# A change to a kernel

A Trainium2 kernel in raw Bass. Each change is traced through the code before it is run; then its result is given, and at the end why.

## The inputs

From the reference program:

~~~python
kernel_name = 'mk_flamingo_gated_d1_seqx_r4_252ca5'
~~~

The reference program's inputs, by name, type and shape:

~~~text
x: float32 [16, 100, 512]
ctx_2048: float32 [16, 361, 512]
g_xattn: float32 [1]
g_ffn: float32 [1]
L0_xattn_Wq: float32 [512, 512]
L0_xattn_Wk: float32 [512, 512]
L0_xattn_Wv: float32 [512, 512]
L0_ffn_router_w: float32 [8, 512]
L0_ffn_w_gate_up: float32 [8, 512, 2048]
L0_ffn_w_down: float32 [8, 1024, 512]
L0_ffn_shared_gate_up: float32 [512, 2048]
L0_ffn_shared_down: float32 [1024, 512]
~~~

## The kernel

This version passes the check below. Parts that the changes do not touch are left out, as marked.

~~~python
from contextlib import ExitStack
import concourse.bass as bass
from concourse import mybir
F32 = mybir.dt.float32
F32R = mybir.dt.float32r
F16 = mybir.dt.float16
I32 = mybir.dt.int32
U32 = mybir.dt.uint32
ALU = mybir.AluOpType
ACT = mybir.ActivationFunctionType
AX = mybir.AxisListType
MULT, ADD, SUB = ALU.mult, ALU.add, ALU.subtract
P = 128
# ... lines 14 to 23 stand in the diff
PV_SLOT = 4
OUT_SLOTS = (15, 27)
X1_SLOT = 13
PAIR = ((0, 0), (0, 1), (1, 0))
CT = 4
FQ = 256
KF = FQ // P
SLOTS = 2 * P
NT = SLOTS // P
ROUTE_V = 19
ROUTE_STEPS = 15
class Waits:
    def __init__(self, engine):
        self.engine, self.seen = engine, {}
    def wait_ge(self, sem, value):
        if value > self.seen.get(sem.name, 0):
            self.engine.wait_ge(sem, value)
            self.seen[sem.name] = value
class Kernel:
    pass
def carver(arena):
    offset = 0
    def carve(rows, shape, dt):
        nonlocal offset
        count = 1
        for n in shape:
            count *= n
        words = -(-count * mybir.dt.size(dt) // 4)
        view = arena[0:rows, offset:offset + words]
        offset += words
        assert offset <= arena.shape[1]
        if dt != arena.dtype:
            view = view.bitcast(dt)[:, 0:count]
        if len(shape) == 1:
            return view
        names = " ".join("abcd"[:len(shape)])
        return view.rearrange(f"p ({names}) -> p {names}", **dict(zip("abcd", shape)))
    return carve
def lay_out(k, nc, stack):
    def sem(name):
        return stack.enter_context(nc.semaphore(name))
    def sb(name, shape, dt, scope=stack):
        return scope.enter_context(nc.sbuf_tensor(name, shape, dt))
    k.bank = [stack.enter_context(nc.psum_tensor(f"bank{i}", [P, 512], F32)) for i in range(8)]
    N, B, D, KD, H = k.N, k.B, k.D, k.KD, k.H
    k.ident32 = sb("ident32", [P, P], F32)
    k.ident16 = sb("ident16", [P, P], F16)
    k.gates = sb("gates", [P, 2], F32)
    k.x_all = sb("x_all", [N, B, D], F32)
    k.ln_raw = sb("ln_raw", [N, B, 6], F32)
    k.ln_mv = sb("ln_mv", [N, B, 2], F32)
    k.ln_var = sb("ln_var", [N, B], F32)
# ... lines 76 to 82 stand in the diff
        def buf(name, shape, dt):
# ... lines 84 to 90 stand in the diff
        k.k_raw = carve(P, [k.NMT, D], F32)
        k.q_raw = carve(N, [D], F32)
        k.sumsq = [buf(f"sumsq{i}", [P, k.NMT + 1, H], F32) for i in range(2)]
        k.rms = [buf(f"rms{i}", [P, k.NMT + 1, H], F32) for i in range(2)]
        k.rms_tmp = buf("rms_tmp", [P, k.NMT + 1, H], F32)
        k.normed = [buf(f"normed{i}", [P, D], F32) for i in range(2)]
# ... lines 97 to 107 stand in the diff
    carve_r, carve = carver(arena_r), carver(arena)
    def late(name, shape, dt):
        return sb(name, shape, dt)
    k.w_raw = [carve(P, [PART], F32) for _ in range(2)]
    k.w_split = [[[carve_r(P, [PART], F32R) for _ in range(2)] for _ in range(3)]]
    k.xnT = [[carve_r(P, [KD, CW], F32R) for _ in range(2)] for _ in range(2)]
    k.wrT = [carve_r(P, [KD, P], F32R) for _ in range(2)]
    k.rows = [carve(P, [D], F32) for _ in range(4)]
    k.logitsT = carve(E, [CW], F32)
    k.logits = carve(N, [CT, E], F32)
# ... lines 118 to 131 left out
    k.before = carve(N, [N], F16)
    k.ones16 = carve(N, [N], F16)
    k.sweep_edges = carve(1, [MS], F32)
    k.sweeps_f = carve(1, [2], F32)
    k.sweeps = carve(1, [1], I32)
    k.none_fill = carve(P, [E * k.CAP // P], I32)
    k.list_ids = carve(P, [E, NT], I32)
    k.w_raw += [late(f"w_raw{i}", [P, PART], F32) for i in range(2, 4)]
    k.xnT += [[late(f"xnT_{p}{c}", [P, KD, CW], F32R) for p in ("hi", "lo")] for c in range(2, NCH)]
    k.w_split += [[[late(f"w{n}{s}_{p}", [P, PART], F32R) for p in ("hi", "lo")]
# ... lines 142 to 165 stand in the diff
        sem(n) for n in ("scored", "exped", "weighted", "outs_cleared", "outs_taken", "out_turned",
                         "finish_v", "x1_made"))
    k.moe_constants, k.router_zero, k.router_turned, k.router_high, k.router_low = (
        sem(n) for n in ("moe_constants", "router_zero", "router_turned", "router_high", "router_low"))
    k.rt_normal, k.rt_turned, k.rt_high, k.rt_low, k.rt_small = (
        sem(n) for n in ("rt_normal", "rt_turned", "rt_high", "rt_low", "rt_small"))
    k.logits_made, k.logits_copied, k.logits_turned, k.gate_tanh, k.ranked, k.xs_made = (
        sem(n) for n in ("logits_made", "logits_copied", "logits_turned", "gate_tanh", "ranked", "xs_made"))
    k.counts_made, k.sweeps_v = (sem(n) for n in ("counts_made", "sweeps_v"))
    k.shared_down, k.x2_made, k.y_cleared = (sem(n) for n in ("shared_down", "x2_made", "y_cleared"))
    k.first = sweep_semaphores(sem, "first", it0=16, u0=4)
    k.again = sweep_semaphores(sem, "again", it0=0, u0=0)
class Sweep:
    pass
def sweep_semaphores(sem, name, it0, u0):
    r = Sweep()
    r.name, r.it0, r.u0 = name, it0, u0
    r.w_in = [sem(f"{name}_w_in{i}") for i in range(4)]
    r.w_high, r.w_low = sem(f"{name}_w_high"), sem(f"{name}_w_low")
    r.gu, r.silu, r.mult = sem(f"{name}_gu"), sem(f"{name}_silu"), sem(f"{name}_mult")
    r.h_high, r.h_low, r.routed_down = (sem(f"{name}_{n}") for n in ("h_high", "h_low", "routed_down"))
    r.ids_in = sem(f"{name}_ids_in")
    r.rows_in = [sem(f"{name}_rows_in{i}") for i in range(4)]
    r.xt_turned, r.xt_high, r.xt_low = (sem(f"{name}_{n}") for n in ("xt_turned", "xt_high", "xt_low"))
    r.residual_in = [sem(f"{name}_residual_in{i}") for i in range(NT)]
    r.y_added = sem(f"{name}_y_added")
    r.y_out = [sem(f"{name}_y_out{i}") for i in range(NT)]
    return r
def windows(k, s):
    return [(it, s - 24 * it) for it in (s // 24 - 1, s // 24, s // 24 + 1) if -2 <= it < k.B]
def unit_at(k, s):
    return (s // 24, s % 24 // 3, s % 3) if 0 <= s < 24 * k.B else None
def turn_order(k):
# ... lines 199 to 205 stand in the diff
    return order, {name: n for n, name in enumerate(order)}
def bank_of_turn(k, name):
    return (k.turn_place[name] + 1) % 2
def projection_end(i):
    return (12 * i + 11) * 24 // 84
def taken_slot(i):
    return max(projection_end(i) + 1, PACK_SLOTS[0] + 1) if i == 1 else projection_end(i) + 1
# ... lines 213 to 232 stand in the diff
            if 0 <= it + 1 < k.B:
                for t in range(4):
                    for half in range(2):
                        if i == PACK_T_SLOTS[t][half]:
                            pe_turn_pack(k, PE, w, it + 1, t, half)
# ... lines 238 to 242 left out
                    if i == 3 * g + PV_SLOT:
                        pe_weighted_values(k, PE, w, it, g)
        if s == 354:
            pe_turn_router(k, PE, w)
# ... lines 247 to 284 stand in the diff
    t = i // 2
    rows, j, (a, c) = k.rows_of(t), m // 3, PAIR[m % 3]
# ... lines 287 to 296 stand in the diff
                w.wait_ge(k.v_copied, 3 * b_ + i_ // 2 + 1)
            else:
                w.wait_ge(k.squared, 4 * b_ + i_ // 2 + 1)
    product = PE.matmul(bank[0:rows, :], k.srcT[t % 2][a][:, j, 0:rows], weight, start=(m == 0), stop=(m == 11))
    if m == 11:
        product.then_inc(k.projected, 1)
def pe_turn_pack(k, PE, w, b, t, half):
    rows, pack = (P, k.k_pack[t]) if t < k.NMT else (k.N, k.q_pack)
# ... lines 305 to 308 left out
    wait_turn_bank(k, w, ("pack", b, t, half))
    pairs = k.H // 4
    psum = turned_pack(k, b, t, half)
    for a in range(pairs):
        pair = pairs * half + a
        turned = PE.transpose(psum[:, a, 0:rows], pack[0:rows, 2 * pair:2 * pair + 2, :].rearrange("p a c -> p (a c)"),
                              k.ident16[0:rows, 0:rows])
    turned.then_inc(k.pack_turned, 1)
def turned_pack(k, b, t, half):
    bank = k.bank[bank_of_turn(k, ("pack", b, t, half))]
# ... lines 319 to 328 left out
def pe_weighted_values(k, PE, w, b, g):
    n = 8 * b + g
    w.wait_ge(k.outs_cleared, 2)
# ... lines 332 to 341 left out
def pe_turn_outputs(k, PE, w, b, z):
    w.wait_ge(k.outs_taken, 8 * b + 4 * z + 4)
    wait_turn_bank(k, w, ("out", b, z))
    bank = k.bank[bank_of_turn(k, ("out", b, z))]
    for j in range(4):
        turned = PE.transpose(bank[0:k.N, P * j:P * j + P], k.outT[z][:, j, :], k.ident32[:])
    turned.then_inc(k.out_turned, 1)
def act_attention(k):
# ... lines 350 to 363 stand in the diff
        for it, i in windows(k, s):
            if it + 2 < k.B:
                for t in range(4):
                    if i == SRC_SLOTS[t] + 1:
# ... lines 368 to 386 left out
            act_router_high(k, A, w)
        if 355 <= s < 355 + ROUTE_STEPS:
            act_route(k, A, w, 0, s - 355)
        if 355 + ROUTE_STEPS <= s < 355 + ROUTE_STEPS + 2:
# ... lines 391 to 420 stand in the diff
    i = 2 * t + 1 if t < k.NMT else 6
    rows = k.rows_of(t)
    dst = k.k_raw[0:rows, t, :] if t < k.NMT else k.q_raw
    psum = projection_bank(k, b, i)[0:rows, :]
    n = 4 * b + t
    w.wait_ge(k.projected, 7 * b + i + 1)
    w.wait_ge(k.scaled, n - 3)
    A.activation(dst, psum, ACT.Copy).then_inc(k.raw_copied, 1)
    w.wait_ge(k.summed, n)
    A.activation(k.square[0:rows, :], psum, ACT.Square).then_inc(k.squared, 1)
def act_copy_values(k, A, w, b, t):
    m = k.rows_of(t)
    psum = projection_bank(k, b, 2 * t)[0:m, :].rearrange("p (h d) -> p h d", d=HD)
    w.wait_ge(k.projected, 7 * b + 2 * t + 1)
    w.wait_ge(k.weighted, 8 * (b - 2))
    A.activation(k.values[b % 3][0:m, t, :, 0:HD], psum, ACT.Copy).then_inc(k.v_copied, 1)
# ... lines 437 to 440 left out
def normed_view(k, t):
    return k.normed[t % 2][0:k.rows_of(t), :].rearrange("p (h d) -> p h d", d=HD)
def act_pack_high(k, A, w, b, t):
    rows, _, pack, (first, second), _ = pack_views(k, t)
    wide = pack[0:rows, :, first:second + HD].rearrange("p h (s d) -> p h s d", d=HD)[:, :, ::(second - first) // HD, :]
    w.wait_ge(k.scaled, 4 * b + t + 1)
    w.wait_ge(k.pack_turned, 8 * (b - 1) + 2 * t + 2)
    A.activation(wide, normed_view(k, t).unsqueeze(2).to_broadcast([rows, k.H, 2, HD]), ACT.Copy).then_inc(k.pack_high, 1)
def act_copy_pack(k, A, w, b, t, half):
    psum = turned_pack(k, b, t, half)
# ... lines 451 to 456 stand in the diff
        for z in range(2):
            rows = slice(k.HROW * z, k.HROW * z + k.HROW)
            copied = A.activation(k.qT[b % 2][rows, pairs, k.N * z:k.N * z + k.N].bitcast(F32),
                                  psum[rows, :, 0:k.N].bitcast(F32), ACT.Copy)
    copied.then_inc(k.kt_copied, 1)
def act_exp(k, A, w, s):
# ... lines 463 to 466 left out
    A.activation(k.probs[n % 2][:, t],
                 k.bank[4 + s % 2][:, 0:GH * k.N].rearrange("p (h n) -> p h n", h=GH),
                 ACT.Exp, scale=float(HD) ** -0.5).then_inc(k.exped, 1)
def act_take_outputs(k, A, w, b, g):
    z = g // 4
    w.wait_ge(k.weighted, 8 * b + g + 1)
    w.wait_ge(k.out_turned, 2 * b + z - 1)
    A.activation(k.outT[z][:, g % 4, :], k.bank[6 + g % 2][:, 0:k.N], ACT.Copy).then_inc(k.outs_taken, 1)
def dve_attention(k):
# ... lines 476 to 493 stand in the diff
                    if i == SRC_SLOTS[t] + 2:
                        dve_source_low(k, V, w, it + 2, t)
                if i == SRC_SLOTS[3] - 2:
                    dve_normalise_x(k, V, w, it + 2)
                for n in range(7):
                    if i == taken_slot(n) + 1:
# ... lines 500 to 510 stand in the diff
                        dve_scale(k, V, w, it + 1, t)
                    if it + 1 == 0 and i == PACK_SLOTS[t] + 2:
                        w.wait_ge(k.pack_high, t + 1)
                        pack_low(k, V, t).then_inc(k.pack_low_v, 1)
# ... lines 515 to 517 left out
        for c in range(4):
            dve_layer_norm(k, V, w, c, 1, s - 96 * (c + 1) - X1_SLOT)
# ... lines 520 to 524 left out
            dve_route(k, V, w, 0, s - 355)
        if 355 + ROUTE_STEPS <= s < 355 + ROUTE_STEPS + 2:
            dve_part_low(k, k.first, V, w, s - 355 - ROUTE_STEPS)
    return w
# ... lines 529 to 591 stand in the diff
    else:
        w.wait_ge(k.pack_low_v, n - 1)
    V.tensor_tensor(normed_view(k, t), src[0:rows].rearrange("p (h d) -> p h d", d=HD),
                    k.rms[b % 2][0:rows, t, :].unsqueeze(2).to_broadcast([rows, k.H, HD]), MULT).then_inc(k.scaled, 1)
def pack_low(k, engine, t):
    rows, _, pack, (first, _), low = pack_views(k, t)
    return engine.tensor_tensor(pack[0:rows, :, low:low + HD], normed_view(k, t), pack[0:rows, :, first:first + HD], SUB)
def dve_finish(k, V, w, b, z, step):
# ... lines 600 to 612 stand in the diff
        w.wait_ge(k.gates_ready, 1)
        w.wait_ge(k.finish_v, 2 * n + 2)
        V.scalar_tensor_tensor(out=xb, in0=o, scalar=k.gates[0:k.N, 0:1], in1=xb, op0=MULT, op1=ADD).then_inc(k.x1_made, 1)
def pool_attention(k):
    G, w = k.G, Waits(k.G)
    G.memset(k.ident32[:], 0.0).then_inc(k.ident32_made, 1)
# ... lines 619 to 661 stand in the diff
    if place < 2:
        w.wait_ge(k.squared, 4 * k.B)
        return
    c, i = divmod(place - 3, 7)
# ... lines 666 to 675 left out
def pe_turn_router(k, PE, w):
    bank = route_bank(k, 0)
    w.wait_ge(k.router_in, 16)
    wait_route_bank(k, w, 0)
    for j in range(k.KD):
        turned = PE.transpose(bank[:, P * j:P * j + k.E], k.rows[0][0:k.E, P * j:P * j + P], k.ident32[0:k.E, 0:k.E])
    turned.then_inc(k.router_turned, 1)
    w.wait_ge(k.moe_constants, k.n_moe_constants)
def act_router_high(k, A, w):
    w.wait_ge(k.router_turned, 1)
    w.wait_ge(k.router_zero, 2)
    A.activation(k.wrT[0][:, :, 0:k.E], turned_rows(k, route_bank(k, 0), k.E), ACT.Copy).then_inc(k.router_high, 1)
def dve_router_zero(k, V, w):
    w.wait_ge(k.projected, 7 * k.B)
    w.wait_ge(k.moe_constants, k.n_moe_constants)
    for t in k.wrT:
        V.tensor_copy(t[:], k.rows[1][:].rearrange("p (k c) -> p k c", k=k.KD)).then_inc(k.router_zero, 1)
def dve_router_low(k, V, w):
    w.wait_ge(k.router_high, 1)
    V.tensor_tensor(k.wrT[1][:, :, 0:k.E], turned_rows(k, route_bank(k, 0), k.E),
                    k.wrT[0][:, :, 0:k.E].bitcast(F32), SUB).then_inc(k.router_low, 1)
def pe_route(k, PE, w, c, step):
    place = 1 + 7 * c
    j = step - 1
    if 0 <= j < CT:
        w.wait_ge(k.rt_normal, CT * c + j + 1)
        wait_route_bank(k, w, place + j)
        bank = route_bank(k, place + j)
        for i in range(k.KD):
            turned = PE.transpose(bank[:, P * i:P * i + k.N], k.rows[j][0:k.N, P * i:P * i + P],
                                  k.ident32[0:k.N, 0:k.N])
        turned.then_inc(k.rt_turned, 1)
    if step == CT + 3:
        bank = route_bank(k, place + CT)
# ... lines 710 to 717 left out
    if step == CT + 4:
        bank = route_bank(k, place + CT + 1)
        w.wait_ge(k.logits_copied, c + 1)
        wait_route_bank(k, w, place + CT + 1)
        for i in range(CT):
            turned = PE.transpose(bank[0:k.N, k.E * i:k.E * i + k.E], k.logitsT[:, k.N * i:k.N * i + k.N],
                                  k.ident32[0:k.E, 0:k.E])
        turned.then_inc(k.logits_turned, 1)
    if step == CT + 7:
        bank = route_bank(k, place + CT + 2)
# ... lines 728 to 736 left out
def act_route(k, A, w, c, step):
    place = 1 + 7 * c
    j = step - 2
    if 0 <= j < CT:
        w.wait_ge(k.rt_turned, CT * c + j + 1)
        A.activation(k.xnT[c][0][:, :, k.N * j:k.N * j + k.N], turned_rows(k, route_bank(k, place + j), k.N),
                     ACT.Copy).then_inc(k.rt_high, 1)
    if step == CT + 3:
        w.wait_ge(k.logits_made, c + 1)
        w.wait_ge(k.logits_turned, c)
        A.activation(k.logitsT[:], route_bank(k, place + CT)[0:k.E, 0:k.CW], ACT.Copy).then_inc(k.logits_copied, 1)
    if step == CT + 5:
        w.wait_ge(k.rt_small, ROUTE_V * c + 5)
        A.activation(k.gate[:], k.top[:, :, 0], ACT.Tanh, scale=0.5).then_inc(k.gate_tanh, 1)
def dve_route(k, V, w, c, step):
    b0 = CT * c
    before = ROUTE_V * c
# ... lines 754 to 760 stand in the diff
        V.tensor_scalar(k.rows[step][0:k.N, :], k.x_all[:, b, :], k.ln_mv[:, b, 0:1], k.ln_rstd[:, b:b + 1],
                        SUB, MULT).then_inc(k.rt_normal, 1)
    j = step - 3
    if 0 <= j < CT:
        high, low = (t[:, :, k.N * j:k.N * j + k.N] for t in k.xnT[c])
        w.wait_ge(k.rt_high, CT * c + j + 1)
        V.tensor_tensor(low, turned_rows(k, route_bank(k, place + j), k.N), high.bitcast(F32),
                        SUB).then_inc(k.rt_low, 1)
    if step == CT + 5:
# ... lines 770 to 772 left out
        w.wait_ge(k.rt_small, before + 1)
        for i in range(CT):
            V.max(k.top[:, i, :], k.logits[:, i, :]).then_inc(k.rt_small, 1)
    if step == CT + 6:
        w.wait_ge(k.rt_small, before + 5)
# ... lines 778 to 780 left out
        V.tensor_scalar(k.gate[:], k.gate[:], 0.5, 0.5, MULT, ADD).then_inc(k.rt_small, 1)
        w.wait_ge(k.rt_small, before + 9)
        V.tensor_copy(k.expert[:], k.top_index[:, :, 0]).then_inc(k.rt_small, 1)
        w.wait_ge(k.rt_small, before + 10)
        V.tensor_tensor(k.gate_rstd[:], k.gate[:], k.ln_rstd[:, b0:b0 + CT], MULT).then_inc(k.rt_small, 1)
        w.wait_ge(k.rt_small, before + 11)
        V.tensor_tensor(k.onehot[:], k.columns[:].unsqueeze(1).to_broadcast([k.N, CT, k.E]),
                        k.expert[:].unsqueeze(2).to_broadcast([k.N, CT, k.E]), ALU.is_equal).then_inc(k.rt_small, 1)
    for j in range(CT):
        if step == CT + 7 + j // 2:
            b = b0 + j
            w.wait_ge(k.rt_small, before + 12)
            w.wait_ge(k.rt_turned, CT * c + j + 1)
            V.tensor_scalar(k.rows[j][0:k.N, :], k.x_all[:, b, :], k.ln_mv[:, b, 0:1], k.gate_rstd[:, j:j + 1],
                            SUB, MULT).then_inc(k.xs_made, 1)
    if step == CT + 9:
        w.wait_ge(k.rt_small, before + 13)
        V.tensor_reduce(k.chunk_count[:], k.onehot[:].rearrange("n j e -> n e j"), AX.X, ADD).then_inc(k.rt_small, 1)
        w.wait_ge(k.ranked, c + 1)
        V.tensor_tensor(k.place[:], route_bank(k, place + CT + 2)[0:k.N, 0:CT * k.E]
                        .rearrange("n (j e) -> n j e", j=CT),
                        k.list_base[:].unsqueeze(1).to_broadcast([k.N, CT, k.E]), ADD).then_inc(k.rt_small, 1)
        w.wait_ge(k.rt_small, before + 14)
        V.tensor_tensor(k.counted[:, (c + 1) % 2, :], k.chunk_count[:], k.counted[:, c % 2, :],
                        ADD).then_inc(k.rt_small, 1)
        w.wait_ge(k.rt_small, before + 15)
        V.tensor_tensor(k.place[:], k.place[:], k.onehot[:], MULT).then_inc(k.rt_small, 1)
    if step == CT + 10:
        w.wait_ge(k.rt_small, before + 17)
        V.tensor_reduce(k.slot_f[:], k.place[:], AX.X, ADD).then_inc(k.rt_small, 1)
        w.wait_ge(k.rt_small, before + 18)
# ... lines 812 to 825 left out
def pool_moe_constants(k, G, w):
    w.wait_ge(k.projected, 7 * k.B)
    w.wait_ge(k.summed, 4 * k.B)
    w.wait_ge(k.scaled, 4 * k.B)
    G.iota(k.token_id[:], [[k.N, k.B]], base=0, channel_multiplier=1).then_inc(k.moe_constants, 1)
# ... lines 831 to 836 left out
    G.iota(k.none_fill[:], [[0, k.E * k.CAP // P]], base=k.T, channel_multiplier=0).then_inc(k.moe_constants, 1)
    G.memset(k.ones16[:], 1.0).then_inc(k.moe_constants, 1)
    G.memset(k.counted[:], 0.0).then_inc(k.moe_constants, 1)
    for t in k.rows:
        G.memset(t[:], 0.0).then_inc(k.moe_constants, 1)
    w.wait_ge(k.moe_constants, 7)
# ... lines 843 to 868 stand in the diff
    for part in range(2):
        sp_load_part(k, k.first, SP, w, part)
    w.wait_ge(k.moe_constants, k.n_moe_constants)
    SP.dma_start(k.rows[0][0:k.E, :], k.w_router).then_inc(k.router_in, 16)
    return w
def part_source(k, r, part):
    u, which = divmod(part, 3)
# ... lines 876 to 886 left out
def sp_load_part(k, r, SP, w, part):
    src = part_source(k, r, part)
    w.wait_ge(r.w_low, part - 3)
    SP.dma_start(k.w_raw[part % 4][:].rearrange("p (a c) -> p a c", a=src.shape[1]), src).then_inc(r.w_in[part % 4], 16)
# ... lines 891 to 895 left out
def act_part_high(k, r, A, w, part):
    u, which = divmod(part, 3)
    w.wait_ge(r.w_in[part % 4], 16 * (part // 4 + 1))
    if u >= 3:
        wait_unit_used(k, r, w, u - 3)
    A.activation(k.w_split[u % 3][which][0][:], k.w_raw[part % 4][:], ACT.Copy).then_inc(r.w_high, 1)
def dve_part_low(k, r, V, w, part):
    u, which = divmod(part, 3)
    high, low = k.w_split[u % 3][which]
    w.wait_ge(r.w_high, part + 1)
    V.tensor_tensor(low[:], k.w_raw[part % 4][:], high[:].bitcast(F32), SUB).then_inc(r.w_low, 1)
def product_bank(r, it, j, which):
    return which if it < r.it0 else 2 * j + which
def pe_gate_up(k, r, PE, w, it, u, j, which, xs, width):
    bank = k.bank[product_bank(r, it, j, which)]
    weight = [t[:].rearrange("p (k f) -> p k f", k=k.KD) for t in k.w_split[u % 3][which]]
    w.wait_ge(r.w_low, 3 * u + which + 1)
# ... lines 913 to 922 left out
def act_silu(k, r, A, w, it, j, width):
    w.wait_ge(r.gu, 4 * it + 2 * j + 1)
    w.wait_ge(r.h_low, 2 * it + j - 1)
    A.activation(k.hidden[j][:, 0:width], k.bank[product_bank(r, it, j, 0)][:, 0:width], ACT.Silu).then_inc(r.silu, 1)
def act_h_high(k, r, A, w, it, j, width):
# ... lines 928 to 932 left out
    A.activation(k.hT[it % 2][0][:, j, 0:width], k.hidden[j][:, 0:width], ACT.Copy).then_inc(r.h_high, 1)
def dve_mult(k, r, V, w, it, j, width):
# ... lines 935 to 937 left out
    V.tensor_tensor(h, k.bank[product_bank(r, it, j, 1)][:, 0:width], h, MULT).then_inc(r.mult, 1)
def dve_h_low(k, r, V, w, it, j, width):
    w.wait_ge(r.h_high, 2 * it + j + 1)
    V.tensor_tensor(k.hT[it % 2][1][:, j, 0:width], k.hidden[j][:, 0:width],
                    k.hT[it % 2][0][:, j, 0:width].bitcast(F32), SUB).then_inc(r.h_low, 1)
def pe_down(k, r, PE, w, it, u, r0, rows, bank, first, last):
    weight = [t[:].rearrange("p (k n) -> p k n", k=KF) for t in k.w_split[u % 3][2]]
    w.wait_ge(r.w_low, 3 * u + 3)
# ... lines 946 to 963 left out
def pe_shared(k, PE, w):
    r = k.first
    w.wait_ge(k.finish_v, 4 * k.B)
    for it in range(16):
# ... lines 968 to 991 left out
        for chunk, step in route_at(point + j):
            pe_route(k, PE, w, chunk, step)
def act_shared(k, A, w):
    r = k.first
    w.wait_ge(k.x1_made, 2 * k.B)
    for it in range(16):
# ... lines 998 to 1008 left out
        for part in shared_splits(it):
# ... lines 1010 to 1015 left out
def act_shared_out(k, A, w, it, point):
    q, c = divmod(it, 4)
    for j in range(CT):
        for chunk, step in route_at(point + j):
            act_route(k, A, w, chunk, step)
    if q == k.NQ - 1:
        w.wait_ge(k.x2_made, 4 * it + 4)
        A.dma_start(k.x2_rows[k.CW * c:k.CW * c + k.CW, :].rearrange("(b n) d -> n b d", n=k.N),
                    k.x_all[:, CT * c:CT * c + CT, :]).then_inc(k.x2_out, 16)
def dve_shared(k, V, w):
    r = k.first
    w.wait_ge(k.x1_made, 2 * k.B)
    for it in range(16):
# ... lines 1029 to 1039 left out
        for part in shared_splits(it):
# ... lines 1041 to 1046 left out
def dve_shared_add(k, V, w, it, point):
    for j in range(CT):
        b = CT * (it % 4) + j
        for chunk, step in route_at(point + j):
# ... lines 1051 to 1054 left out
        V.scalar_tensor_tensor(out=k.x_all[:, b, :], in0=k.bank[4 + j][0:k.N, :], scalar=k.gates[0:k.N, 1:2],
                               in1=k.x_all[:, b, :], op0=MULT, op1=ADD).then_inc(k.x2_made, 1)
def dve_count_sweeps(k, V, w):
# ... lines 1058 to 1062 left out
    V.tensor_reduce(k.sweeps_f[:, 1:2], k.sweep_edges[:], AX.X, ADD).then_inc(k.sweeps_v, 1)
    w.wait_ge(k.sweeps_v, 3)
    V.tensor_copy(k.sweeps[:], k.sweeps_f[:, 1:2]).then_inc(k.sweeps_v, 1)
def pool_shared(k, G, w):
    r = k.first
    w.wait_ge(k.x1_made, 2 * k.B)
# ... lines 1069 to 1071 left out
        for chunk, step in route_at(point):
            pool_route(k, G, w, chunk, step)
    pool_gather(k, r, G, w, 0)
def sp_shared(k, SP, w):
    w.wait_ge(k.x1_made, 2 * k.B)
    for part in range(2, n_parts(k, k.first)):
# ... lines 1078 to 1080 left out
def pe_turn_rows(k, r, PE, w, e, i):
# ... lines 1082 to 1089 left out
    bank = k.bank[turned_bank(e, i)]
    for j in range(k.KD):
        turned = PE.transpose(bank[:, P * j:P * j + P], k.rows[n % 4][:, P * j:P * j + P], k.ident32[:])
    turned.then_inc(r.xt_turned, 1)
def act_rows_high(k, r, A, w, e, i):
# ... lines 1095 to 1100 left out
    A.activation(k.xnT[e % 2][0][:, :, P * i:P * i + P], turned_rows(k, k.bank[turned_bank(e, i)], P),
                 ACT.Copy).then_inc(r.xt_high, 1)
def dve_rows_low(k, r, V, w, e, i):
    high, low = (t[:, :, P * i:P * i + P] for t in k.xnT[e % 2])
    w.wait_ge(r.xt_high, NT * e + i + 1)
    V.tensor_tensor(low, turned_rows(k, k.bank[turned_bank(e, i)], P), high.bitcast(F32), SUB).then_inc(r.xt_low, 1)
def act_load_ids(k, r, A, w, index):
    if r is k.first:
        w.wait_ge(k.table_out, 16 * k.B)
# ... lines 1110 to 1206 left out
def dve_add_residual(k, r, V, w, e):
    for i in range(NT):
        w.wait_ge(r.routed_down, NT * (4 * e + 3) + i + 1)
        w.wait_ge(r.residual_in[i], 16 * (e + 1))
        V.scalar_tensor_tensor(out=k.y_rows[i][:], in0=k.bank[4 + NT * (e % 2) + i][:], scalar=k.gates[:, 1:2],
                               in1=k.y_rows[i][:], op0=MULT, op1=ADD).then_inc(r.y_added, 1)
def pool_routed(k, r, G, w):
    for e in range(k.E):
        if e + 1 < k.E:
            pool_gather(k, r, G, w, e + 1)
        if e:
            pool_scatter(k, r, G, w, e - 1)
        pool_gather_residual(k, r, G, w, e)
# ... lines 1220 to 1234 stand in the diff
    k.rows_of = lambda t: min(P, k.M - P * t) if t < k.NMT else k.N
    k.first_slot, k.last_slot = -55, 24 * k.B + 18
    k.turn_names, k.turn_place = turn_order(k)
    k.n_constants, k.n_moe_constants = 3 + 2 + 4 + 2, 12
    k.E, k.F = w_down.shape[0], w_down.shape[1]
    k.T, k.NCH, k.CW, k.NQ = k.B * k.N, k.B // CT, CT * k.N, k.F // FQ
    k.MAX_SWEEPS = -(-k.T // SLOTS)
    k.CAP = k.MAX_SWEEPS * SLOTS
    k.gated_rows = nc.dram_tensor("gated_rows", (k.T, k.D), F32).ap()
# ... lines 1244 to 1246 left out
    stack = ExitStack()
# ... lines 1248 to 1279 left out
    for part in range(n_parts(k, r)):
# ... lines 1281 to 1288 left out
    for part in range(3):
# ... lines 1290 to 1294 left out
    for part in range(3):
# ... lines 1296 to 1309 left out
_INS = ["x", "ctx_2048", "g_xattn", "g_ffn", "L0_xattn_Wq", "L0_xattn_Wk", "L0_xattn_Wv",
        "L0_ffn_router_w", "L0_ffn_w_gate_up", "L0_ffn_w_down", "L0_ffn_shared_gate_up",
        "L0_ffn_shared_down"]
def kernel(**inputs):
    import numpy as np
    import concourse.bacc as bacc
# ... lines 1316 to 1323 stand in the diff
    build_program(nc, *args, out)
    result = run_bass_kernel_spmd(nc, [arrays], core_ids=[0])
    return result.results[0]["out"]
~~~

## The check

Each version is built for the chip and then run in the instruction-level simulator with its race detector on. The run must end, and the outputs must be finite and agree with the reference within bounds. A version can fail by a data race, a semaphore race, a deadlock, NaN or inf, wrong values, a read of memory that it has not written, or a refusal by the build. The simulator fills memory that was never written with NaN and refuses most reads of bytes that still belong to an earlier tile. The race detector takes semaphore waits and drains, with what follows from them, as order. Queue order serves between TensorE's matmuls and transposes, except in the row-tile case below; on another engine it does not order a compute instruction's write after an earlier compute instruction's read, whatever the distance. It also counts as data races, when nothing orders them, two engines on one PSUM bank and 32-partition quadrant, reads included; two matmuls from different row tiles of one tiling mode into one bank and quadrant; and two Pool instructions in which different Q7 cores both read or both write the same 16 partitions, the cores being counted from each operand's start partition. A wait on an engine's compute instruction covers its earlier compute instructions. Most reads of SBUF or PSUM bytes last written under another tensor's name are refused, padding included.

## Change 1, to the kernel above

~~~diff
--- before.py
+++ after.py
@@ -14,10 +14,13 @@
 LN_EPS = 1e-5
 RMS_EPS = 1e-6
 RSQRT_MAGIC = 0x5F3759DF
-RSQRT_STEPS = 13
+RSQRT_STEPS = 10
+LN_EVENTS = 2 * 4 + 1 + RSQRT_STEPS
+RMS_EVENTS = 1 + RSQRT_STEPS
 HD = 16
 GH = 4
 SRC_SLOTS = (-3, 0, 9, 17)
+WEIGHT_SLOTS = (-55, -49, -46)
 RMS_SLOT = 25
 PACK_SLOTS = (8, 10, 12, 15)
 PACK_T_SLOTS = ((11, 12), (13, 14), (15, 16), (18, 20))
@@ -76,7 +79,7 @@
     k.ln_rstd = sb("ln_rstd", [N, B], F32)
     k.ln_tmp = sb("ln_tmp", [N, B], F32)
     arena_r = sb("arena_f32r", [P, 2 * 3 * KD * D + 2 * 2 * KD * P + 32], F32R)
-    arena = sb("arena_f32", [P, (5 + 1 + 1 + k.NMT + 1) * D], F32)
+    arena = sb("arena_f32", [P, 2 * KD * k.M + (1 + 1 + k.NMT + 1) * D], F32)
     carve_r, carve = carver(arena_r), carver(arena)
     scope = ExitStack()
     with scope:
@@ -84,7 +87,7 @@
             return sb(name, shape, dt, scope)
         k.wqT = [carve_r(P, [KD, D], F32R) for _ in range(2)]
         k.wkvT = [carve_r(P, [KD, 2, D], F32R) for _ in range(2)]
-        k.raw = [carve(P, [D], F32) for _ in range(5)]
+        k.ctx_raw = [carve(P, [KD, k.M], F32) for _ in range(2)]
         k.srcT = [[carve_r(P, [KD, P], F32R) for _ in range(2)] for _ in range(2)]
         k.xn = carve(N, [D], F32)
         k.square = carve(P, [D], F32)
@@ -97,11 +100,13 @@
         k.k_pack = [buf(f"k_pack{t}", [P, H, k.HROW], F16) for t in range(k.NMT)]
         k.q_pack = buf("q_pack", [N, H, k.HROW], F16)
         k.kT = [buf(f"kT{i}", [P, H // 2, k.NMT * P], F16) for i in range(2)]
+        k.w_stage = [t[:].rearrange("p a c -> p (a c)").bitcast(F32)[:, 0:KD * D]
+                     .rearrange("p (k d) -> p k d", k=KD) for t in k.kT]
         k.qT = [buf(f"qT{i}", [P, H // 2, 2 * N], F16) for i in range(2)]
         k.values = [buf(f"values{i}", [P, k.NMT, H, HD + 1], F32) for i in range(3)]
         k.probs = [buf(f"probs{i}", [P, k.NMT, GH, N], F32) for i in range(2)]
         k.outT = [buf(f"outT{i}", [P, 4, N], F32) for i in range(2)]
-        k.heads_out = buf("heads_out", [N, H, HD], F32)
+        k.heads_out = buf("heads_out", [N, H // 2, HD], F32)
         k.inv_sum = buf("inv_sum", [N, H], F32)
     E, CW, NCH, MS = k.E, k.CW, k.NCH, k.MAX_SWEEPS
     PART = KD * FQ
@@ -142,24 +147,25 @@
                    for n in ("gate", "up", "down")] for s in range(1, 3)]
     k.hT = [[late("hT_hi0", [P, KF, CW], F32R), late("hT_lo0", [P, KF, CW], F32R)],
             [late("hT_hi1", [P, KF, CW], F32R), carve_r(P, [KF, CW], F32R)]]
-    k.hidden = [carve(P, [CW], F32), late("hidden1", [P, CW], F32)]
+    k.hidden = [carve(P, [CW], F32) for _ in range(2)]
     k.y_rows = [late(f"y_rows{i}", [P, D], F32) for i in range(NT)]
     lay_out_semaphores(k, sem)
 def lay_out_semaphores(k, sem):
     k.x_in = [sem(f"x_in{i}") for i in range(4)]
-    k.raw_in = [sem(f"raw_in{i}") for i in range(5)]
+    k.ctx_in = [sem(f"ctx_in{i}") for i in range(2)]
+    k.weights_in = [sem(f"weights_in{i}") for i in range(4)]
     k.gates_in, k.router_in, k.lists_cleared, k.table_out, k.x2_out = (
         sem(n) for n in ("gates_in", "router_in", "lists_cleared", "table_out", "x2_out"))
     k.rows_out = [sem(f"rows_out{i}") for i in range(4)]
     k.gates_ready, k.ident32_made, k.ident16_made, k.constants_made = (
         sem(n) for n in ("gates_ready", "ident32_made", "ident16_made", "constants_made"))
-    k.w_turned, k.w_high, k.w_low = (sem(n) for n in ("w_turned", "w_high", "w_low"))
-    k.ln_v, k.ln_p, k.xn_made = (sem(n) for n in ("ln_v", "ln_p", "xn_made"))
+    k.w_high, k.w_low = (sem(n) for n in ("w_high", "w_low"))
+    k.ln_v, k.xn_made = (sem(n) for n in ("ln_v", "xn_made"))
     k.src_turned, k.src_high, k.src_low, k.projected = (
         sem(n) for n in ("src_turned", "src_high", "src_low", "projected"))
     k.v_copied, k.raw_copied, k.squared, k.summed = (
         sem(n) for n in ("v_copied", "raw_copied", "squared", "summed"))
-    k.rms_v, k.rms_p, k.scaled = (sem(n) for n in ("rms_v", "rms_p", "scaled"))
+    k.rms_v, k.scaled = (sem(n) for n in ("rms_v", "scaled"))
     k.pack_high, k.pack_low_v, k.pack_low_p, k.pack_turned, k.kt_copied = (
         sem(n) for n in ("pack_high", "pack_low_v", "pack_low_p", "pack_turned", "kt_copied"))
     k.scored, k.exped, k.weighted, k.outs_cleared, k.outs_taken, k.out_turned, k.finish_v, k.x1_made = (
@@ -199,7 +205,7 @@
     order = []
     for s in range(k.first_slot, k.last_slot):
         for it, i in windows(k, s):
-            order += [("src", it + 2, t) for t in range(4) if it + 2 < k.B and i == SRC_SLOTS[t]]
+            order += [("src", it + 2)] if it + 2 < k.B and i == SRC_SLOTS[3] else []
             order += [("pack", it + 1, t, half) for t in range(4) for half in range(2)
                       if 0 <= it + 1 < k.B and i == PACK_T_SLOTS[t][half]]
             order += [("out", it, z) for z in range(2) if it >= 0 and i == OUT_SLOTS[z]]
@@ -213,20 +219,14 @@
 def pe_attention(k):
     PE, w = k.PE, Waits(k.PE)
     w.wait_ge(k.ident32_made, 2)
-    for n in range(8):
-        pe_turn_weight(k, PE, w, n)
-    w.wait_ge(k.w_low, 8)
     w.wait_ge(k.ident16_made, 1)
     for s in range(k.first_slot, k.last_slot):
         if unit_at(k, s + 1):
             pe_scores(k, PE, w, s + 1)
-        if -55 <= s < -51:
-            pe_turn_weight(k, PE, w, 8 + s + 55)
         for it, i in windows(k, s):
             if it + 2 < k.B:
-                for t in range(4):
-                    if i == SRC_SLOTS[t]:
-                        pe_turn_source(k, PE, w, it + 2, t)
+                if i == SRC_SLOTS[3]:
+                    pe_turn_source(k, PE, w, it + 2)
                 for n in range(84):
                     if n * 24 // 84 == i:
                         pe_project(k, PE, w, it + 2, n)
@@ -247,38 +247,22 @@
         if 355 <= s < 355 + ROUTE_STEPS:
             pe_route(k, PE, w, 0, s - 355)
     return w
-def weight_bank(n):
-    return (0, 2, 3, 4, 5, 6)[n % 6] if n < 8 else 4 + n - 8
-def pe_turn_weight(k, PE, w, n):
-    w.wait_ge(k.raw_in[n % 5], 16 * (n // 5 + 1))
-    w.wait_ge(k.w_low, n - 5)
-    for j in range(k.KD):
-        turned = PE.transpose(k.bank[weight_bank(n)][:, P * j:P * j + P], k.raw[n % 5][:, P * j:P * j + P],
-                              k.ident32[:])
-    turned.then_inc(k.w_turned, 1)
 def wait_turn_bank(k, w, name):
     place = k.turn_place[name]
     if place >= 2:
         kind, *at = k.turn_names[place - 2]
         if kind == "src":
-            w.wait_ge(k.src_low, 4 * at[0] + at[1] + 1)
+            w.wait_ge(k.src_low, 4 * at[0] + 4)
         elif kind == "out":
             w.wait_ge(k.finish_v, 4 * at[0] + 2 * at[1] + 2)
         else:
             w.wait_ge(k.kt_copied, 8 * at[0] + 2 * at[1] + at[2] + 1)
-def pe_turn_source(k, PE, w, b, t):
-    rows = k.rows_of(t)
-    if t < k.NMT:
-        n = 12 + k.NMT * b + t
-        src = k.raw[n % 5][0:rows, :]
-        w.wait_ge(k.raw_in[n % 5], 16 * (n // 5 + 1))
-    else:
-        src = k.xn
-        w.wait_ge(k.xn_made, b + 1)
-    wait_turn_bank(k, w, ("src", b, t))
-    bank = k.bank[bank_of_turn(k, ("src", b, t))]
+def pe_turn_source(k, PE, w, b):
+    w.wait_ge(k.xn_made, b + 1)
+    wait_turn_bank(k, w, ("src", b))
+    bank = k.bank[bank_of_turn(k, ("src", b))]
     for j in range(k.KD):
-        turned = PE.transpose(bank[:, P * j:P * j + rows], src[:, P * j:P * j + P], k.ident32[0:rows, 0:rows])
+        turned = PE.transpose(bank[:, P * j:P * j + k.N], k.xn[:, P * j:P * j + P], k.ident32[0:k.N, 0:k.N])
     turned.then_inc(k.src_turned, 1)
 def pe_project(k, PE, w, b, n):
     i, m = divmod(n, 12)
@@ -287,10 +271,9 @@
     place = 7 * b + i
     bank = k.bank[2 + (place + 1) % 2]
     weight = k.wqT[c][:, j] if i == 6 else k.wkvT[c][:, j, 1 - i % 2, :]
+    w.wait_ge(k.w_low, 2 * (2 if i == 6 else i % 2) + j // 2 + 1)
     if m == 0:
         w.wait_ge(k.src_low, 4 * b + t + 1)
-        if i == 6:
-            w.wait_ge(k.w_low, 12)
         if place >= 2:
             b_, i_ = divmod(place - 2, 7)
             if i_ in (0, 2, 4):
@@ -350,14 +333,14 @@
     A, w = k.A, Waits(k.A)
     for i, g in enumerate((k.g_xattn, k.g_ffn)):
         A.dma_start(k.gates[:, i:i + 1], g.rearrange("(a n) -> a n", a=1).to_broadcast([P, 1])).then_inc(k.gates_in, 16)
-    for n in range(8):
-        act_weight_high(k, A, w, n)
-    w.wait_ge(k.constants_made, k.n_constants)
     for s in range(k.first_slot, k.last_slot):
+        if s in WEIGHT_SLOTS:
+            for n in range(2):
+                act_weight_high(k, A, w, 2 * WEIGHT_SLOTS.index(s) + n)
+        if s == -24:
+            w.wait_ge(k.constants_made, k.n_constants)
         if unit_at(k, s):
             act_exp(k, A, w, s)
-        if -54 <= s < -50:
-            act_weight_high(k, A, w, 8 + s + 54)
         if s == -24:
             w.wait_ge(k.gates_in, 32)
             A.activation(k.gates[:], k.gates[:], ACT.Tanh).then_inc(k.gates_ready, 1)
@@ -391,30 +374,31 @@
             act_part_high(k, k.first, A, w, s - 355 - ROUTE_STEPS)
     return w
 def weight_views(k, n):
-    bank = k.bank[weight_bank(n)]
-    kind, j = divmod(n, 4)
-    if kind == 2:
-        src = bank[:].rearrange("p (k c) -> p k c", k=k.KD)
-        return src, *(t[:, :, P * j:P * j + P] for t in k.wqT)
-    src = bank[:].rearrange("p (k c s) -> p k s c", k=k.KD, s=2)
-    c0 = k.D // 2 * kind + P // 2 * j
-    return src, *(t[:, :, :, c0:c0 + P // 2] for t in k.wkvT)
+    kind, half = divmod(n, 2)
+    j = slice(2 * half, 2 * half + 2)
+    split = [t[:, j, :] for t in k.wqT] if kind == 2 else [t[:, j, 1 - kind, :] for t in k.wkvT]
+    return k.w_stage[kind % 2][:, j, :], *split
 def act_weight_high(k, A, w, n):
     src, high, _ = weight_views(k, n)
-    w.wait_ge(k.w_turned, n + 1)
+    w.wait_ge(k.weights_in[n % 4], 16 * (n // 4 + 1))
     A.activation(high, src, ACT.Copy).then_inc(k.w_high, 1)
 def source_views(k, b, t):
     rows = k.rows_of(t)
-    bank = k.bank[bank_of_turn(k, ("src", b, t))]
-    psum = bank[:].rearrange("p (k r) -> p k r", k=k.KD)[:, :, 0:rows]
-    return psum, *(s[:, :, 0:rows] for s in k.srcT[t % 2])
+    if t < k.NMT:
+        src = k.ctx_raw[b % 2][:, :, P * t:P * t + rows]
+    else:
+        src = k.bank[bank_of_turn(k, ("src", b))][:].rearrange("p (k r) -> p k r", k=k.KD)[:, :, 0:rows]
+    return src, *(s[:, :, 0:rows] for s in k.srcT[t % 2])
 def act_source_high(k, A, w, b, t):
-    psum, high, _ = source_views(k, b, t)
+    src, high, _ = source_views(k, b, t)
     n = 4 * b + t
-    w.wait_ge(k.src_turned, n + 1)
+    if t < k.NMT:
+        w.wait_ge(k.ctx_in[b % 2], 16 * (b // 2 + 1))
+    else:
+        w.wait_ge(k.src_turned, b + 1)
     if n >= 2:
         w.wait_ge(k.projected, 7 * ((n - 2) // 4) + min(2 * ((n - 2) % 4) + 1, 6) + 1)
-    A.activation(high, psum, ACT.Copy).then_inc(k.src_high, 1)
+    A.activation(high, src, ACT.Copy).then_inc(k.src_high, 1)
 def projection_bank(k, b, i):
     return k.bank[2 + (7 * b + i + 1) % 2]
 def act_take_heads(k, A, w, b, t):
@@ -451,6 +435,7 @@
     pairs = slice(k.H // 4 * half, k.H // 4 * (half + 1))
     w.wait_ge(k.pack_turned, 8 * b + 2 * t + half + 1)
     w.wait_ge(k.scored, 24 * (b - 1))
+    w.wait_ge(k.w_low, 6)
     if t < k.NMT:
         copied = A.activation(k.kT[b % 2][:, pairs, P * t:P * t + P].bitcast(F32), psum.bitcast(F32), ACT.Copy)
     else:
@@ -476,18 +461,18 @@
     V, w = k.V, Waits(k.V)
     w.wait_ge(k.ident32_made, 2)
     V.tensor_copy(k.ident16[:], k.ident32[:]).then_inc(k.ident16_made, 1)
-    for n in range(8):
-        dve_weight_low(k, V, w, n)
-    w.wait_ge(k.constants_made, k.n_constants)
+    for bank in k.bank[6:8]:
+        V.memset(bank[:, 0:k.N], 0.0).then_inc(k.outs_cleared, 1)
     for s in range(k.first_slot, k.last_slot):
-        if -53 <= s < -49:
-            dve_weight_low(k, V, w, 8 + s + 53)
-        if s == -49:
-            w.wait_ge(k.w_low, 12)
-            for bank in k.bank[6:8]:
-                V.memset(bank[:, 0:k.N], 0.0).then_inc(k.outs_cleared, 1)
+        if s in WEIGHT_SLOTS:
+            for n in range(2):
+                dve_weight_low(k, V, w, 2 * WEIGHT_SLOTS.index(s) + n)
+        if s == -47:
+            w.wait_ge(k.constants_made, 2)
+        if s == -24:
+            w.wait_ge(k.constants_made, k.n_constants)
         for c in range(4):
-            dve_layer_norm(k, V, w, c, 0, s + 42 - 5 * c)
+            dve_layer_norm(k, V, w, c, 0, s + (41 - 14 * c))
         for it, i in windows(k, s):
             if it + 2 < k.B:
                 for t in range(4):
@@ -500,11 +485,7 @@
                         if n not in (0, 2, 4):
                             dve_sum_squares(k, V, w, it + 2, n // 2)
                 if i == RMS_SLOT:
-                    dve_rms_begin(k, V, w, it + 2)
-                if it + 2 == 0 and i == RMS_SLOT + 1:
-                    for step in range(1, RSQRT_STEPS):
-                        w.wait_ge(k.rms_v, step + 1)
-                        rsqrt_step(V, k.rms[0][:], k.rms_tmp[:], k.sumsq[0][:], step).then_inc(k.rms_v, 1)
+                    dve_rms(k, V, w, it + 2)
             if 0 <= it + 1 < k.B:
                 for t in range(4):
                     if i == PACK_SLOTS[t]:
@@ -529,63 +510,64 @@
 def rsqrt_step(engine, y, t, x, i):
     if i == 0:
         return engine.tensor_scalar(y.bitcast(I32), x.bitcast(I32), -0.5, float(RSQRT_MAGIC), MULT, ADD)
-    if i % 4 == 1:
-        return engine.tensor_tensor(t, y, y, MULT)
-    if i % 4 == 2:
+    if i % 3 == 1:
+        return engine.scalar_tensor_tensor(out=t, in0=y, scalar=-0.5, in1=y, op0=MULT, op1=MULT)
+    if i % 3 == 2:
         return engine.tensor_tensor(t, t, x, MULT)
-    if i % 4 == 3:
-        return engine.tensor_scalar(t, t, -0.5, 1.5, MULT, ADD)
-    return engine.tensor_tensor(y, y, t, MULT)
+    return engine.scalar_tensor_tensor(out=y, in0=t, scalar=1.5, in1=y, op0=ADD, op1=MULT)
 def dve_weight_low(k, V, w, n):
     src, high, low = weight_views(k, n)
     w.wait_ge(k.w_high, n + 1)
     V.tensor_tensor(low, src, high.bitcast(F32), SUB).then_inc(k.w_low, 1)
 def dve_layer_norm(k, V, w, c, x1, step):
-    n = 4 * x1 + c
+    before = LN_EVENTS * (4 * x1 + c)
     if 0 <= step < CT:
         if x1:
             w.wait_ge(k.x1_made, 2 * (CT * c + CT))
         else:
             w.wait_ge(k.x_in[c], 16)
         V.bn_stats(k.ln_raw[:, CT * c + step, :], k.x_all[:, CT * c + step, :]).then_inc(k.ln_v, 1)
+    part = slice(CT * c, CT * c + CT)
     if step == CT:
-        part = slice(CT * c, CT * c + CT)
-        w.wait_ge(k.ln_v, 10 * n + 4)
+        w.wait_ge(k.ln_v, before + 4)
         for b in range(CT * c, CT * c + CT):
             V.bn_aggr(k.ln_mv[:, b, :], k.ln_raw[:, b, :]).then_inc(k.ln_v, 1)
-        w.wait_ge(k.ln_v, 10 * n + 8)
+        w.wait_ge(k.ln_v, before + 8)
         V.tensor_scalar(k.ln_var[:, part], k.ln_mv[:, part, 1], LN_EPS, None, ADD).then_inc(k.ln_v, 1)
-        w.wait_ge(k.ln_v, 10 * n + 9)
+        w.wait_ge(k.ln_v, before + 9)
         rsqrt_step(V, k.ln_rstd[:, part], k.ln_tmp[:, part], k.ln_var[:, part], 0).then_inc(k.ln_v, 1)
+    if step == CT + 1:
+        for i in range(1, RSQRT_STEPS):
+            w.wait_ge(k.ln_v, before + 9 + i)
+            rsqrt_step(V, k.ln_rstd[:, part], k.ln_tmp[:, part], k.ln_var[:, part], i).then_inc(k.ln_v, 1)
 def dve_source_low(k, V, w, b, t):
-    psum, high, low = source_views(k, b, t)
+    src, high, low = source_views(k, b, t)
     w.wait_ge(k.src_high, 4 * b + t + 1)
-    V.tensor_tensor(low, psum, high.bitcast(F32), SUB).then_inc(k.src_low, 1)
+    V.tensor_tensor(low, src, high.bitcast(F32), SUB).then_inc(k.src_low, 1)
 def dve_normalise_x(k, V, w, b):
-    w.wait_ge(k.ln_p, 12 * (b // CT + 1))
-    w.wait_ge(k.src_turned, 4 * b)
+    w.wait_ge(k.ln_v, LN_EVENTS * (b // CT + 1))
+    w.wait_ge(k.src_turned, b)
     V.tensor_scalar(k.xn, k.x_all[:, b, :], k.ln_mv[:, b, 0:1], k.ln_rstd[:, b:b + 1], SUB, MULT).then_inc(k.xn_made, 1)
-def rms_done(k, b):
-    return (k.rms_v, 1 + RSQRT_STEPS) if b == 0 else (k.rms_p, 12 * b)
 def dve_sum_squares(k, V, w, b, t):
     rows = k.rows_of(t)
     w.wait_ge(k.squared, 4 * b + t + 1)
     if b >= 2:
-        w.wait_ge(*rms_done(k, b - 2))
+        w.wait_ge(k.rms_v, RMS_EVENTS * (b - 1))
     V.tensor_reduce(k.sumsq[b % 2][0:rows, t, :], k.square[0:rows, :].rearrange("p (h d) -> p h d", d=HD),
                     AX.X, ADD).then_inc(k.summed, 1)
-def dve_rms_begin(k, V, w, b):
+def dve_rms(k, V, w, b):
     s = k.sumsq[b % 2][:]
-    before = 0 if b == 0 else 1 + RSQRT_STEPS + 2 * (b - 1)
+    before = RMS_EVENTS * b
     w.wait_ge(k.summed, 4 * b + 4)
     V.tensor_scalar(s, s, 1.0 / HD, RMS_EPS, MULT, ADD).then_inc(k.rms_v, 1)
     w.wait_ge(k.scaled, 4 * (b - 2) + 4)
-    w.wait_ge(k.rms_v, before + 1)
-    rsqrt_step(V, k.rms[b % 2][:], k.rms_tmp[:], s, 0).then_inc(k.rms_v, 1)
+    for step in range(RSQRT_STEPS):
+        w.wait_ge(k.rms_v, before + step + 1)
+        rsqrt_step(V, k.rms[b % 2][:], k.rms_tmp[:], s, step).then_inc(k.rms_v, 1)
 def dve_scale(k, V, w, b, t):
     rows, src, _, _, _ = pack_views(k, t)
     n = 4 * b + t
-    w.wait_ge(*rms_done(k, b))
+    w.wait_ge(k.rms_v, RMS_EVENTS * (b + 1))
     w.wait_ge(k.raw_copied, n + 1)
     if n >= 6:
         w.wait_ge(k.pack_low_p, n - 5)
@@ -600,13 +582,13 @@
     n = 2 * b + z
     heads = slice(16 * z, 16 * z + 16)
     turned = k.bank[bank_of_turn(k, ("out", b, z))][0:k.N, :].rearrange("n (h c) -> n h c", c=32)
-    o = k.heads_out[:, heads, :]
+    o = k.heads_out[:]
     xb = k.x_all[:, b, :].rearrange("p (h d) -> p h d", d=HD)[:, heads, :]
     if step == 0:
         w.wait_ge(k.out_turned, n + 1)
         V.reciprocal(k.inv_sum[:, heads], turned[:, :, HD]).then_inc(k.finish_v, 1)
         w.wait_ge(k.finish_v, 2 * n + 1)
-        w.wait_ge(k.x1_made, n - 1)
+        w.wait_ge(k.x1_made, n)
         V.tensor_tensor(o, turned[:, :, 0:HD], k.inv_sum[:, heads].unsqueeze(2).to_broadcast([k.N, 16, HD]),
                         MULT).then_inc(k.finish_v, 1)
     if step == 1:
@@ -619,43 +601,24 @@
     w.wait_ge(k.ident32_made, 1)
     G.affine_select(out=k.ident32[:], in_=k.ident32[:], compare_op=ALU.not_equal, fill=1.0, base=0,
                     pattern=[[-1, P]], channel_multiplier=1).then_inc(k.ident32_made, 1)
+    for t in k.sumsq:
+        G.memset(t[:], 1.0).then_inc(k.constants_made, 1)
     for t in k.values:
         G.memset(t[:, :, :, HD:HD + 1], 1.0).then_inc(k.constants_made, 1)
-    for t in k.sumsq:
-        G.memset(t[:], 1.0).then_inc(k.constants_made, 1)
     for t in k.k_pack + [k.q_pack] + k.qT:
         G.memset(t[:].bitcast(F32), 0.0).then_inc(k.constants_made, 1)
     for s in range(k.first_slot, k.last_slot):
-        for c in range(4):
-            if s == -42 + 5 * c + CT:
-                pool_layer_norm(k, G, w, c, 0)
         for it, i in windows(k, s):
-            if 0 < it + 2 < k.B and i == RMS_SLOT + 1:
-                pool_rms(k, G, w, it + 2)
             if 0 < it + 1 < k.B:
                 for t in range(4):
                     if i == PACK_SLOTS[t] + 2:
                         w.wait_ge(k.pack_high, 4 * (it + 1) + t + 1)
                         pack_low(k, G, t).then_inc(k.pack_low_p, 1)
-        for c in range(4):
-            if s == 96 * (c + 1) + X1_SLOT + CT:
-                pool_layer_norm(k, G, w, c, 1)
         if s == 352:
             pool_moe_constants(k, G, w)
         if 355 <= s < 355 + ROUTE_STEPS:
             pool_route(k, G, w, 0, s - 355)
     return w
-def pool_layer_norm(k, G, w, c, x1):
-    n, part = 4 * x1 + c, slice(CT * c, CT * c + CT)
-    w.wait_ge(k.ln_v, 10 * n + 10)
-    for step in range(1, RSQRT_STEPS):
-        w.wait_ge(k.ln_p, 12 * n + step - 1)
-        rsqrt_step(G, k.ln_rstd[:, part], k.ln_tmp[:, part], k.ln_var[:, part], step).then_inc(k.ln_p, 1)
-def pool_rms(k, G, w, b):
-    w.wait_ge(k.rms_v, 1 + RSQRT_STEPS + 2 * b)
-    for step in range(1, RSQRT_STEPS):
-        w.wait_ge(k.rms_p, 12 * (b - 1) + step - 1)
-        rsqrt_step(G, k.rms[b % 2][:], k.rms_tmp[:], k.sumsq[b % 2][:], step).then_inc(k.rms_p, 1)
 def route_bank(k, place):
     return k.bank[2 + place % 2]
 def wait_route_bank(k, w, place):
@@ -754,7 +717,7 @@
     place = 1 + 7 * c
     if step < CT:
         b = b0 + step
-        w.wait_ge(k.ln_p, 12 * (4 + c + 1))
+        w.wait_ge(k.ln_v, LN_EVENTS * (4 + c + 1))
         if c == 0 and step == 0:
             w.wait_ge(k.router_turned, 1)
         w.wait_ge(k.rows_out[step], 16 * c)
@@ -843,26 +806,29 @@
     G.affine_select(out=k.before[:], in_=k.ones16[:], compare_op=ALU.is_gt, fill=0.0, base=0,
                     pattern=[[1, k.N]], channel_multiplier=-1).then_inc(k.moe_constants, 1)
     G.dma_start(k.lists.rearrange("(p c) o -> p (c o)", p=P), k.none_fill[:]).then_inc(k.lists_cleared, 16)
+def sp_load_weights(k, SP, w, kind):
+    w.wait_ge(k.w_low, 2 * (kind - 1))
+    for half in range(2):
+        j = slice(2 * half, 2 * half + 2)
+        SP.dma_start(k.w_stage[kind % 2][:, j, :], (k.w_v, k.w_k, k.w_q)[kind][:, j, :]).then_inc(k.weights_in[2 * (kind % 2) + half], 16)
+def sp_load_context(k, SP, w, b):
+    if b >= 2:
+        w.wait_ge(k.src_low, 4 * (b - 2) + k.NMT)
+    SP.dma_start(k.ctx_raw[b % 2], k.ctxT[b]).then_inc(k.ctx_in[b % 2], 16)
+def sp_load_x(k, SP, c):
+    SP.dma_start(k.x_all[:, CT * c:CT * c + CT, :],
+                 k.x[CT * c:CT * c + CT].rearrange("b n d -> n b d")).then_inc(k.x_in[c], 16)
 def sp_attention(k):
     SP, w = k.SP, Waits(k.SP)
-    weights = [(t, j) for t in (k.w_k, k.w_v, k.w_q) for j in range(k.KD)]
-    tiles = [(b, t) for b in range(k.B) for t in range(k.NMT)]
-    for n in range(12 + len(tiles)):
-        if n >= 17:
-            b, t = tiles[n - 17]
-            w.wait_ge(k.src_turned, 4 * b + t + 1)
-        else:
-            w.wait_ge(k.w_turned, n - 4)
-        if n < 12:
-            t, j = weights[n]
-            SP.dma_start(k.raw[n % 5][:], t[P * j:P * j + P, :]).then_inc(k.raw_in[n % 5], 16)
-        else:
-            b, t = tiles[n - 12]
-            rows = k.rows_of(t)
-            SP.dma_start(k.raw[n % 5][0:rows, :], k.ctx[b, P * t:P * t + rows, :]).then_inc(k.raw_in[n % 5], 16)
-        for c in {18: (0, 1), 19: (2, 3)}.get(n, ()):
-            SP.dma_start(k.x_all[:, CT * c:CT * c + CT, :],
-                         k.x[CT * c:CT * c + CT].rearrange("b n d -> n b d")).then_inc(k.x_in[c], 16)
+    sp_load_weights(k, SP, w, 0)
+    sp_load_context(k, SP, w, 0)
+    sp_load_weights(k, SP, w, 1)
+    sp_load_x(k, SP, 0)
+    sp_load_weights(k, SP, w, 2)
+    for b in range(1, k.B):
+        sp_load_context(k, SP, w, b)
+        for c in range(1, 4) if b == 1 else ():
+            sp_load_x(k, SP, c)
     w.wait_ge(k.projected, 7 * k.B)
     w.wait_ge(k.summed, 4 * k.B)
     w.wait_ge(k.scaled, 4 * k.B)
@@ -1220,15 +1186,15 @@
     pool_scatter(k, r, G, w, k.E - 1)
     for i in range(NT):
         w.wait_ge(r.y_out[i], 16 * k.E)
-def build_program(nc, x, ctx, g_xattn, g_ffn, w_q, w_k, w_v, w_router, w_gate_up, w_down,
+def build_program(nc, x, ctxT, g_xattn, g_ffn, w_q, w_k, w_v, w_router, w_gate_up, w_down,
                   w_sh_gate_up, w_sh_down, out):
     k = Kernel()
     k.PE, k.A, k.V, k.G, k.SP = nc.tensor, nc.scalar, nc.vector, nc.gpsimd, nc.sync
-    k.x, k.ctx, k.g_xattn, k.g_ffn, k.w_q, k.w_k, k.w_v = x, ctx, g_xattn, g_ffn, w_q, w_k, w_v
+    k.x, k.ctxT, k.g_xattn, k.g_ffn, k.w_q, k.w_k, k.w_v = x, ctxT, g_xattn, g_ffn, w_q, w_k, w_v
     k.w_router, k.w_gate_up, k.w_down = w_router, w_gate_up, w_down
     k.w_sh_gate_up, k.w_sh_down = w_sh_gate_up, w_sh_down
     k.B, k.N, k.D = x.shape
-    k.M = ctx.shape[1]
+    k.M = ctxT.shape[3]
     k.KD, k.H = k.D // P, k.D // HD
     k.HROW = P // 2
     k.NMT = -(-k.M // P)
@@ -1316,8 +1282,14 @@
     from concourse.bass_utils import run_bass_kernel_spmd
     nc = bacc.Bacc("TRN2", target_bir_lowering=False, num_devices=1)
     arrays, args = {}, []
+    def by_partition(t):
+        return t.reshape(-1, P, t.shape[-1]).transpose(1, 0, 2)
+    kv = np.concatenate([inputs["L0_xattn_Wk"], inputs["L0_xattn_Wv"]])
+    laid_out = {"ctx_2048": np.stack([by_partition(np.asarray(c).T) for c in inputs["ctx_2048"]]),
+                "L0_xattn_Wq": by_partition(np.asarray(inputs["L0_xattn_Wq"]).T),
+                "L0_xattn_Wk": by_partition(kv[0::2].T), "L0_xattn_Wv": by_partition(kv[1::2].T)}
     for name in _INS:
-        arrays[name] = np.ascontiguousarray(inputs[name])
+        arrays[name] = np.ascontiguousarray(laid_out.get(name, inputs[name]))
         args.append(nc.dram_tensor(name, arrays[name].shape, mybir.dt.from_np(arrays[name].dtype),
                                    kind="ExternalInput").ap())
     out = nc.dram_tensor("out", arrays["x"].shape, F32, kind="ExternalOutput").ap()
~~~

### Trace

1. Diff, hunk by hunk.
- Constants: `RSQRT_STEPS` 13→10, `LN_EVENTS` = 19, `RMS_EVENTS` = 11, `WEIGHT_SLOTS`.
- Layout: `arena` resized; `ctx_raw` replaces `raw`; `w_stage` views `kT`; `heads_out` is halved; `hidden[1]` moves into the arena.
- Semaphores: `ctx_in` and `weights_in` replace `raw_in`; `w_turned`, `ln_p` and `rms_p` go.
- `turn_order`: one "src" turn per batch, in banks 0/1.
- PE: weight transposes removed, context transposes removed; `pe_project` waits on `w_low` each time.
- ACT/DVE: weight splits at three slots, and the `constants_made` waits move.
- The Newton steps of layer norm and RMS move from Pool to DVE. Layer norm gains a step `CT + 1`.
- `dve_finish`: `x1_made` wait is n instead of n - 1.
- Pool: sumsq memsets come first; the norm functions go.
- `dve_route` waits on `ln_v`. SP loads are rewritten. The host lays out weights and context.

2. Are the weight halves right? Host `L0_xattn_Wv` is `kv[1::2].T`, laid out [P, KD, D]. Kind 0 loads `w_v` and writes `wkvT[:, j, 1 - kind]`, which is s = 1. `pe_project` with even i reads `1 - i % 2` = 1 and waits `w_low` 2*0 + j//2 + 1. Odd i reads s = 0, kind 1, and waits from 3. For i = 6 it waits 5 and 6. Contents and counts match.

3. Can staging be overwritten early? Kind 2 reuses `w_stage[0]` after `w.wait_ge(k.w_low, 2 * (kind - 1))`, that is 2, so both readers of kind 0 are done. `weights_in[0]` then goes 16→32, after the wait for 16 was met. `act_copy_pack` writes `kT` only after `w.wait_ge(k.w_low, 6)`. `kT` holds 16*NMT*128 halfwords; with NMT = 3 that is 3072 words against 2048 staged. The views keep the `kT` tensors' names. No fault here.

4. Context buffers: `ctx_in[b % 2]` reaches 16*(b//2 + 1). The reload for b = 2 waits `src_low` 0 + 3, the last of the three context tiles of b = 0. Each `src_low` follows its `src_high`, so ACT is covered as well. Ordered.

5. Can the turn banks deadlock or collide? In a steady period the order is out z1 (slot 3), packs at 11, 12, 13, 14, 15, out z0 (15), pack (16), src (17), packs 18 and 20. Each waits for the consumer two places back. Pack at 12 waits for out z1 at 3, src at 17 waits for `finish_v` of out z0, and pack at 20 waits `src_low` 4b + 4, which DVE issues at slot 19. Banks 6 and 7 are now cleared at once, and PE no longer uses them earlier; `pe_weighted_values` waits `outs_cleared` 2. Sound.

6. Moved constants waits: DVE waits `constants_made` 2 at s = -47. The first two Pool memsets on `constants_made` are now `sumsq`, and the first `dve_sum_squares` comes later than that. ACT's value copies before s = -24 write 0:HD while the memsets write column HD, so the bytes differ. Packs start after -24. Closed.

7. RMS arithmetic: event 1 scales, then ten rsqrt steps, 11 in all. i%3 gives -0.5*y*y, then *x, then (t + 1.5)*y, three full Newton rounds. Waits run from before + 1 to before + 10. Since the skill's Vector page says DRAIN does not make a same-engine read after write safe, these waits matter, and each is present. `dve_scale` waits 11*(b + 1). Good.

8. Layer norm for x1 = 0: `s + (41 - 14 * c)`. c = 0 runs steps 0..5 at s = -41..-36, and `dve_normalise_x` for b = 0 comes at i = 15, s = -33, waiting 19. c = 3 runs at s = 1..6. Events per call: 4 + 4 + 1 + 1 + 9 = 19. Agreed.

9. Layer norm for x1 = 1: do all six steps get a slot? The call is `dve_layer_norm(k, V, w, c, 1, s - 96 * (c + 1) - X1_SLOT)` with X1_SLOT = 13. For c = 0 the steps 0..5 fall at s = 109..114. For c = 2 they fall at 301..306. For c = 3 step 0 is at 397, step 4 at 401, step 5 at 402.

10. The loop is `range(k.first_slot, k.last_slot)` with `-55, 24 * k.B + 18`. B is 16: four x loads of CT = 4 batches, and `for c in range(4)` over x_all. So last_slot is 402, and the last s run is 401. Step 4 runs for c = 3, but step `CT + 1` does not. The removed Pool call sat at `s == 96 * (c + 1) + X1_SLOT + CT`, which is 401 for c = 3, the last slot, so the old form just fitted.

11. What follows? `ln_v` ends at 7*19 + 10 = 143: four bn_stats, four bn_aggr, the variance and rsqrt step 0 of the eighth group. `dve_route` has `w.wait_ge(k.ln_v, LN_EVENTS * (4 + c + 1))`; for c = 3 that is 152. No printed line outside `dve_attention` calls `dve_layer_norm`, and no printed line outside `dve_layer_norm` increments `ln_v`. Chunks 1 to 3 are routed during the shared phase through `route_at(point + j)`, whose body is left out; the table needs all 16 batches. DVE then stops at 152 before `rt_normal` of chunk 3, and PE stalls on `rt_normal` 13. The route outputs of chunk 3 never come, so the whole kernel hangs.

12. Remaining places. `dve_finish` waits `x1_made` n before writing the single `heads_out`; the x1 norm at slot 13 already needs the batch's step 1 by then, so step 1 of n - 1 comes before step 0 of n. The left-out lines hold its exact slot. The arena is 8M + 3072 words with `hidden` twice; some of the small carves are not printed, so the assertion cannot be totalled.

13. Weighing: staging, context and bank orders close. The missing slot for c = 3's step `CT + 1` is met on every schedule and leaves a wait for 152 against a final 143. An overflow of the arena assertion is only possible. The forecast is a hang in the shared phase, when chunk 3 is routed.

Verdict before the run: it deadlocks (chance of passing: 4 in 100).

### Result

The version deadlocked.

~~~text
DeadlockException: Deadlock detected!
simulate(): machine quiescent with 18 timeline(s) still parked — deadlock:
  The program has branches, so an instruction said to be still to come may never run.
  Core 0: DVE is stuck at I-5083 (EventSemaphore, just before kernel.py:724): ln_v (Sem125) is 143 and must be >= 152. Everything found on this core that adds to it has run; DVE I-4926 (Tens
~~~

## Trying a fix

Steps 9 to 11 found this fault: DVE is stuck at I-5083 on `ln_v`, 143 against 152, which is 7*19 + 10 against 8*19. The nine increments of `CT + 1` for c = 3 need slot 402. The end of the slot range must cover it.

~~~diff
--- before.py
+++ after.py
@@ -1200,5 +1200,5 @@
     k.NMT = -(-k.M // P)
     k.rows_of = lambda t: min(P, k.M - P * t) if t < k.NMT else k.N
-    k.first_slot, k.last_slot = -55, 24 * k.B + 18
+    k.first_slot, k.last_slot = -55, 24 * k.B + X1_SLOT + CT + 2
     k.turn_names, k.turn_place = turn_order(k)
     k.n_constants, k.n_moe_constants = 3 + 2 + 4 + 2, 12
~~~

The range now ends at 384 + 13 + 4 + 2 = 403, so slot 402 runs step 5 of the last group and `ln_v` reaches 152. The added slot is i = 42 of batch 15, beyond every printed slot constant, and `turn_order` gains no entry there. Chunks 1 and 2 were not held by this wait. The risk left is a fault in the later routed phase that the deadlock hid, such as one in the moved `hidden` buffer. Chance of passing: 88 in 100.

The patched version passed the check.

The run confirms that one more slot removes the deadlock and that the later phases pass too; nothing ran on a chip. The patch cures the fault: the missing step is now emitted, no wait is added, and the whole change is kept. The slot loops only run one further pass. Setting `X1_SLOT` one lower would also put step `CT + 1` inside the old range, at 401; that was not tried, and whether the last batch's `dve_finish` comes early enough for it rests on left-out lines.

## Why change 1 failed

The rule comes from the code: a wait must not ask for more increments than the program emits. Before the change `pool_layer_norm` ran all its Newton steps in one call at the last slot, so the range had no room for a further step. A chip would hang too (not run), since the instructions are absent from the program; the Trainium skill's page on hangs names unsatisfiable semaphore waits as a usual cause.

The trace in hindsight. Steps 9 to 11 decided it. Step 12 infers that "step 1 of n - 1 comes before step 0 of n" from the x1 norm; that does not follow, since the norm runs once per four batches, and the slots of `dve_finish` stand in left-out lines. The pass of the patched version, which keeps the `x1_made` wait of n, shows that this wait does not hang. That the program was built settles the arena doubt in step 12. Step 11 left the body of the route schedule open; the message confirms that DVE reaches the wait for 152.

To carry over. When work in a slot-scheduled loop gains an extra step, put the last chunk's last step into the loop's range and compare the emitted increments with the largest wait.
